# A change to a kernel

A Trainium2 kernel in Tile for eight cores. Each change is traced through the code before it is run; then its result is given, and at the end why.

## The inputs

From the reference program:

~~~python
kernel_name = 'mk_prb_d1_jaxref_r8_7d6433'
~~~

The reference program's inputs, by name, type and shape, before any split over the cores:

~~~text
L0_attn_x: bfloat16 [8, 512, 128]
L0_attn_W_Q: bfloat16 [128, 128]
L0_attn_W_K: bfloat16 [128, 128]
L0_attn_W_V: bfloat16 [128, 128]
L0_attn_W_O: bfloat16 [128, 128]
L0_ffn_Wg: bfloat16 [8, 128]
L0_ffn_W1: bfloat16 [8, 352, 128]
L0_ffn_W2: bfloat16 [8, 128, 352]
L0_ffn_W3: bfloat16 [8, 352, 128]
~~~

## The kernel

This version passes the check below.

~~~python
import math
import numpy as np
from concourse import bass, mybir
from concourse.kernels.custom_comms.mesh import tile_mesh_allgather_device
F32 = mybir.dt.float32
I32 = mybir.dt.int32
BF16 = mybir.dt.bfloat16
AF = mybir.ActivationFunctionType
ALU = mybir.AluOpType
AX = mybir.AxisListType
NT = 4
NH = 16
HD = 8
NG = 4
NE = 8
HID = 352
CAP = 192
CH = [(0, 128), (128, 128), (256, 96)]
ALL8 = ("core_a", "core_b", "hbm")
GROUPS = [list(range(8))]
STAND = 1.3
ISQ = 1.0 / math.sqrt(HD)
def input_shard_spec():
    return {
        "L0_attn_x": (ALL8, None, None),
        "L0_ffn_W1": (ALL8, None, None),
        "L0_ffn_W2": (ALL8, None, None),
        "L0_ffn_W3": (ALL8, None, None),
    }
def rope_table():
    inv = 1.0 / 10000.0 ** (np.arange(0, HD, 2, dtype=np.float32) / HD)
    t = (4 * np.arange(128)[:, None] + np.arange(4)[None, :]).astype(np.float32)
    f = t[:, :, None] * inv[None, None, :].astype(np.float32)
    cos = np.repeat(np.cos(f), 2, axis=-1)
    sin = np.repeat(np.sin(f), 2, axis=-1)
    sin[..., 0::2] *= -1.0
    return np.stack([cos, sin], axis=1).astype(np.float32).reshape(128, 64)
def kernel(tc, ins, outs):
    nc = tc.nc
    x, out = ins["L0_attn_x"], outs[0]
    ET_ = mybir.EngineType
    with (
        tc.sbuf_pool(name="c", bufs=1) as cp,
        tc.sbuf_pool(name="w", bufs=2) as wk,
        tc.sbuf_pool(name="pt", bufs=5) as ptp,
        tc.psum_pool(name="sc", bufs=2) as scp,
        tc.psum_pool(name="av", bufs=1) as avp,
        tc.psum_pool(name="mm", bufs=3) as mmp,
        tc.manual_schedule(engines={ET_.PE, ET_.Activation}),
    ):
        V, G, S, T = nc.vector, nc.gpsimd, nc.scalar, nc.tensor
        def mm(shape, dt, name):
            return mmp.tile(shape, dt, tag="mm", name=name)
        xt = cp.tile([128, NT, 128], BF16, name="xt")
        nc.sync.dma_start(out=xt[:], in_=x[0].rearrange("(p i) d -> p i d", i=NT))
        wn = cp.tile([128, 4, 128], BF16, name="wn")
        gn = cp.tile([8, 128], BF16, name="gn")
        tab = cp.tile([128, 2, NT, HD], F32, name="tab")
        nc.sync.dma_start(out=wn[:, 0, :], in_=ins["L0_attn_W_Q"][:, :])
        nc.gpsimd.dma_start(out=wn[:, 1, :], in_=ins["L0_attn_W_K"][:, :])
        nc.sync.dma_start(out=wn[:, 2, :], in_=ins["L0_attn_W_V"][:, :])
        nc.sync.dma_start(
            out=tab[:].rearrange("p a i d -> p (a i d)"), in_=nc.inline_tensor(rope_table(), name="rope")[:, :]
        )
        nc.sync.dma_start(out=gn[:], in_=ins["L0_ffn_Wg"][:, :])
        en = cp.tile([128, 2, 3, 128], BF16, name="en")
        e2 = cp.tile([128, HID], BF16, name="e2")
        for k, nm in enumerate(["L0_ffn_W1", "L0_ffn_W3"]):
            nc.sync.dma_start(
                out=en[:, k, 0:2, :], in_=ins[nm][0, 0:256, :].rearrange("(c p) d -> p c d", p=128)
            )
            nc.sync.dma_start(out=en[0:96, k, 2, :], in_=ins[nm][0, 256:352, :])
        nc.sync.dma_start(out=e2[:], in_=ins["L0_ffn_W2"][0])
        nc.sync.dma_start(out=wn[:, 3, :], in_=ins["L0_attn_W_O"][:, :])
        ident = cp.tile([128, 128], BF16, name="ident")
        G.memset(ident[:], 0.0)
        G.affine_select(
            out=ident[:], in_=ident[:], compare_op=ALU.not_equal, fill=1.0, base=0,
            pattern=[[-1, 128]], channel_multiplier=1,
        )
        warm = cp.tile([128, 1], F32, name="warm")
        V.memset(warm[:], 0.0)
        S.activation(warm[:], warm[:], AF.Exp)
        negones = cp.tile([128, 128], BF16, name="negones")
        V.memset(negones[:], -1.0)
        qp = [cp.tile([128, NT, 4, 32], BF16, name=f"qp{g}") for g in range(NG)]
        kp = [cp.tile([128, NT, 4, 32], BF16, name=f"kp{g}") for g in range(NG)]
        QT = [cp.tile([128, 2, 512], BF16, name=f"QT{g}") for g in range(NG)]
        vaug = cp.tile([128, NT, NH, 32], BF16, name="vaug")
        twice = float(np.frombuffer(np.array([0x3F803F80], np.uint32).tobytes(), np.float32)[0])
        V.memset(kp[0][:, :, :, 24:32], -1.0)
        V.memset(qp[0][:, :, :, 24:32], 0.0)
        V.memset(vaug[:, :, :, 8:32].bitcast(F32), twice)
        mhalf = cp.tile([128, NT], F32, name="mhalf")
        G.memset(mhalf[:], -0.5)
        tri = cp.tile([128, 128], BF16, name="tri")
        G.memset(tri[:], 1.0)
        G.affine_select(
            out=tri[:], in_=tri[:], compare_op=ALU.is_ge, fill=0.0, base=0,
            pattern=[[1, 128]], channel_multiplier=-1,
        )
        G.affine_select(
            out=tri[:], in_=tri[:], compare_op=ALU.not_equal, fill=-1024.0, base=0,
            pattern=[[-1, 128]], channel_multiplier=1,
        )
        A = scp.tile([128, 2, 512], F32, tag="sc", name="A")
        B = scp.tile([128, 2, 1024], BF16, tag="sc", name="B")
        pj0 = A[:, 0, 0:256].rearrange("p (i c) -> p i c", i=NT)
        wb0 = A[:, 0, 256:320]
        pV = A[:, 1, :].rearrange("p (i c) -> p i c", i=NT)
        Av = avp.tile([128, 512], F32, tag="av", name="Av")
        def spin(n):
            for _ in range(n):
                T.matmul(Av[:, 384:512], lhsT=negones[:], rhs=negones[:], start=True, stop=True)
        spin(18)
        px = mm([128, 4, 128], BF16, "px")
        for i in range(NT):
            T.transpose(px[:, i, :], xt[:, i, :], ident[:])
        xT = cp.tile([128, NT, 128], BF16, name="xT")
        S.copy(xT[:], px[:])
        st = cp.tile([128, NT, 6], F32, name="st")
        mv = cp.tile([128, NT, 2], F32, name="mv")
        for i in range(NT):
            V.bn_stats(st[:, i, :], xt[:, i, :])
        for i in range(NT):
            V.bn_aggr(mv[:, i, :], st[:, i, :])
        rs = cp.tile([128, NT], F32, name="rs")
        rs2 = cp.tile([128, NT], F32, name="rs2")
        rs2b = cp.tile([128, NT, 128], BF16, name="rs2b")
        G.tensor_scalar(rs2[:], mv[:, :, 1], 1e-5, None, op0=ALU.add)
        G.tensor_tensor(rs[:], rs2[:], mhalf[:], op=ALU.pow)
        G.tensor_tensor(rs2[:], rs[:], rs[:], op=ALU.mult)
        G.tensor_copy(rs2b[:], rs2[:].unsqueeze(2).to_broadcast([128, NT, 128]))
        WT = cp.tile([128, 392], BF16, name="WT")
        w4 = WT[:, 0:256].rearrange("p (g k c) -> p g k c", g=4, k=2)
        pw = mm([128, 2, 128], BF16, "pw")
        spin(4)
        for k in range(2):
            T.transpose(pw[:, k, :], wn[:, k, :], ident[:])
        S.copy(w4, pw[:].rearrange("p k (g c) -> p g k c", g=4))
        wvc = cp.tile([128, 128], BF16, name="wvc")
        wvs = cp.tile([128, 1], F32, name="wvs")
        rtab = cp.tile([128, 2, NT, HD], F32, name="rtab")
        V.tensor_reduce(wvs[:], wn[:, 2, :], axis=AX.X, op=ALU.add)
        V.tensor_scalar(wvs[:], wvs[:], 1.0 / 128, None, op0=ALU.mult)
        V.tensor_scalar(wvc[:], wn[:, 2, :], wvs[:, 0:1], None, op0=ALU.subtract)
        V.tensor_tensor(
            rtab[:], tab[:], rs[:].unsqueeze(1).unsqueeze(3).to_broadcast([128, 2, NT, HD]), op=ALU.mult
        )
        wbs = cp.tile([128, 264], F32, name="wbs")
        pp = cp.tile([128, NT, 264], F32, name="pp")
        T.matmul(wb0, lhsT=negones[:], rhs=WT[:, 0:64], start=True, stop=True)
        S.copy(wbs[:, 0:64], wb0)
        for i in range(NT):
            T.matmul(pj0[:, i, :], lhsT=xT[:, i, :], rhs=WT[:, 0:64], start=True, stop=True)
        for i in range(NT):
            V.scalar_tensor_tensor(
                pp[:, i, 0:64], wbs[:, 0:64], mv[:, i, 0:1], pj0[:, i, :], op0=ALU.mult, op1=ALU.add
            )
        nq = cp.tile([128, NT, 32], F32, name="nq")
        nk = cp.tile([128, NG, NT, 4], BF16, name="nk")
        zz_ = cp.tile([128, NT, 16], F32, name="zz_")
        zi = cp.tile([128, NT, 16], I32, name="zi")
        def norms(g):
            sq = wk.tile([128, NT, 8, HD], F32, name="sq")
            P = pp[:, :, g * 64 : g * 64 + 64].rearrange("p i (h d) -> p i h d", h=8)
            o = nq[:, :, g * 8 : g * 8 + 4]
            if g == 0:
                S.activation(sq[:], P, AF.Square)
                V.tensor_reduce(nq[:, :, 0:8], sq[:], axis=AX.X, op=ALU.add)
                G.tensor_copy(nk[:, g], nq[:, :, 4:8])
                G.tensor_tensor(o, o, rs2[:].unsqueeze(2).to_broadcast([128, NT, 4]), op=ALU.mult)
                return
            G.tensor_tensor(sq[:], P, P, op=ALU.mult)
            G.tensor_tensor(sq[:, :, :, 0:4], sq[:, :, :, 0:4], sq[:, :, :, 4:8], op=ALU.add)
            G.tensor_tensor(sq[:, :, :, 0:2], sq[:, :, :, 0:2], sq[:, :, :, 2:4], op=ALU.add)
            G.tensor_tensor(nk[:, g], sq[:, :, 4:8, 0], sq[:, :, 4:8, 1], op=ALU.add)
            G.tensor_tensor(o, sq[:, :, 0:4, 0], sq[:, :, 0:4, 1], op=ALU.add)
            G.tensor_tensor(o, o, rs2[:].unsqueeze(2).to_broadcast([128, NT, 4]), op=ALU.mult)
        def ksum(g, ps):
            for i in range(NT):
                T.matmul(ps, lhsT=rs2b[:, i, :], rhs=nk[:, g, i, :], start=(i == 0), stop=(i == NT - 1))
        def standin(g, ps):
            zs = zz_[:, :, g * 4 : g * 4 + 4]
            zo = zi[:, :, g * 4 : g * 4 + 4]
            V.scalar_tensor_tensor(
                zs, nq[:, :, g * 8 : g * 8 + 4], STAND * STAND / 512,
                ps.unsqueeze(1).to_broadcast([128, NT, 4]), op0=ALU.mult, op1=ALU.mult,
            )
            V.tensor_scalar(zo, zs.bitcast(I32), 0.5, 531919360.0, op0=ALU.mult, op1=ALU.add)
            V.tensor_copy(qp[g][:, :, :, 24], zo.bitcast(F32))
        def rope(g, E):
            P = pp[:, :, g * 64 : g * 64 + 64].rearrange("p i (h d) -> p i h d", h=8)
            C = rtab[:, 0].unsqueeze(2).to_broadcast([128, NT, 8, HD])
            Sn = rtab[:, 1].unsqueeze(2).to_broadcast([128, NT, 8, HD])
            a = wk.tile([128, NT, 8, HD], F32, name="ra")
            b = wk.tile([128, NT, 8, HD], F32, name="rb")
            q = wk.tile([128, NT, 8, HD], F32, name="rq")
            E.tensor_tensor(b[:, :, :, 0::2], P[:, :, :, 1::2], Sn[:, :, :, 0::2], op=ALU.mult)
            E.tensor_tensor(b[:, :, :, 1::2], P[:, :, :, 0::2], Sn[:, :, :, 1::2], op=ALU.mult)
            E.tensor_tensor(a[:], P, C, op=ALU.mult)
            if g == 0:
                norms(0)
            E.tensor_tensor(q[:], a[:], b[:], op=ALU.add)
            D = S.copy if E is V else G.tensor_copy
            E.tensor_copy(kp[g][:, :, :, 0:8], q[:, :, 4:8, :])
            E.tensor_copy(qp[g][:, :, :, 0:8], q[:, :, 0:4, :])
            D(kp[g][:, :, :, 8:16], q[:, :, 4:8, :])
            D(qp[g][:, :, :, 16:24], q[:, :, 0:4, :])
            E.tensor_tensor(kp[g][:, :, :, 16:24], q[:, :, 4:8, :], kp[g][:, :, :, 0:8], op=ALU.subtract)
            E.tensor_tensor(qp[g][:, :, :, 8:16], q[:, :, 0:4, :], qp[g][:, :, :, 0:8], op=ALU.subtract)
        pqs = {}
        def flip(g, k):
            if k == 1:
                pqs[g] = mm([128, 2, 512], BF16, "pq")
            for i in range(NT):
                T.transpose(
                    pqs[g][:, k, i * 128 : i * 128 + 128],
                    (qp[g], kp[g])[k][:, i].rearrange("p j c -> p (j c)"), ident[:],
                )
        pvT = B[:, 1, 512:640]
        pgT = B[:, 1, 640:648]
        T.transpose(pvT, wvc[:], ident[:])
        T.transpose(pgT, gn[:], ident[0:8, 0:8])
        S.copy(WT[:, 264:392], pvT)
        S.copy(WT[:, 256:264], pgT)
        for i in range(NT):
            T.matmul(pV[:, i, :], lhsT=xT[:, i, :], rhs=WT[:, 264:392], start=True, stop=True)
        wbr = Av[:, 0:200]
        T.matmul(wbr, lhsT=negones[:], rhs=WT[:, 64:264], start=True, stop=True)
        rest = []
        for i in range(NT):
            if i % 2 == 0:
                r = mm([128, 2, 200], F32, "rest")
            rest.append(r[:, i % 2, :])
            T.matmul(rest[i], lhsT=xT[:, i, :], rhs=WT[:, 64:264], start=True, stop=True)
        ET = HID * 2 + 3 * 128
        mine = cp.tile([128, ET], BF16, name="mine")
        every = cp.tile([128, NE, ET], BF16, name="every")
        pe = [B[:, 0, 0:384], B[:, 0, 384:768], B[:, 1, 0:384]]
        for k in range(2):
            for c, (o, n) in enumerate(CH):
                T.transpose(pe[k][:, o : o + n], en[0:n, k, c, :], ident[0:n, 0:n])
        rope(0, V)
        S.copy(wbs[:, 64:264], wbr)
        flip(0, 1)
        ps0 = Av[:, 256:260]
        ksum(0, ps0)
        standin(0, ps0)
        flip(0, 0)
        S.copy(QT[0][:, 1], pqs[0][:, 1])
        V.tensor_copy(QT[0][:, 0], pqs[0][:, 0])
        for k in range(2):
            S.copy(mine[:, k * HID : k * HID + HID], pe[k][:, 0:HID])
        for i in range(NT):
            S.mul(vaug[:, i, :, 0:8], pV[:, i, :].rearrange("p (h d) -> p h d", h=NH), rs[:, i : i + 1])
        for c, (o, n) in enumerate(CH):
            T.transpose(pe[2][0:n, c * 128 : c * 128 + 128], e2[:, o : o + n], ident[:])
        S.copy(mine[:, 2 * HID : 2 * HID + 256], pe[2][:, 0:256])
        S.copy(mine[0:96, 2 * HID + 256 :], pe[2][0:96, 256:384])
        G.memset(mine[96:128, 2 * HID + 256 :], 0.0)
        tile_mesh_allgather_device(tc, every[:], mine[:], "R p f -> S p R f", replica_groups=GROUPS)
        for g in range(1, NG):
            G.memset(qp[g][:, :, :, 24:32], 0.0)
            G.memset(kp[g][:, :, :, 24:32], -1.0)
        iota = cp.tile([128, CAP], F32, name="iota")
        G.iota(iota[:], pattern=[[1, CAP]], base=0, channel_multiplier=0, allow_small_or_imprecise_dtypes=True)
        iob = cp.tile([128, CAP], BF16, name="iob")
        G.tensor_copy(iob[:], iota[:])
        ones = cp.tile([128, 128], BF16, name="ones")
        G.memset(ones[:], 1.0)
        xn = cp.tile([128, NT, 128], BF16, name="xn")
        def centre(lo, hi):
            for i in range(NT):
                V.scalar_tensor_tensor(
                    pp[:, i, lo:hi], wbs[:, lo:hi], mv[:, i, 0:1], rest[i][:, lo - 64 : hi - 64],
                    op0=ALU.mult, op1=ALU.add,
                )
        lg = cp.tile([128, NT, NE], F32, name="lg")
        m8 = cp.tile([128, NT, 8], F32, name="m8")
        sel = cp.tile([128, NT, NE], BF16, name="sel")
        posf = cp.tile([128, NT, NE], F32, name="posf")
        ex = cp.tile([128, NT, NE], F32, name="ex")
        cwb = cp.tile([128, NT, NE], BF16, name="cwb")
        z1 = cp.tile([128, NT], F32, name="z1")
        z2 = cp.tile([128, NT], F32, name="z2")
        pos = {}
        def route_a():
            V.tensor_tensor(lg[:], pp[:, :, 256:264], rs[:].unsqueeze(2).to_broadcast([128, NT, NE]), op=ALU.mult)
            for i in range(NT):
                V.max(m8[:, i, :], lg[:, i, :])
            V.tensor_tensor(sel[:], lg[:], m8[:, :, 1:2].to_broadcast([128, NT, NE]), op=ALU.is_ge)
            V.tensor_tensor(ex[:], lg[:], m8[:, :, 0:1].to_broadcast([128, NT, NE]), op=ALU.subtract)
        def route_b():
            p = pos[0] = mm([128, NT, NE], F32, "pos")
            T.matmul(p[:], lhsT=tri[:], rhs=sel[:], start=True, stop=False, skip_group_check=True)
            for k in range(1, NT):
                T.matmul(
                    p[:, k:NT, :], lhsT=ones[:], rhs=sel[:, 0 : NT - k, :], start=False, stop=(k == NT - 1),
                    skip_group_check=True,
                )
            S.activation(ex[:], ex[:], AF.Exp)
        def route_c():
            V.tensor_scalar(posf[:], pos[0][:], 1024.0, None, op0=ALU.add)
        def route_d():
            V.tensor_reduce(z1[:], ex[:], axis=AX.X, op=ALU.add)
            V.tensor_tensor(ex[:], sel[:], ex[:], op=ALU.mult)
            V.tensor_reduce(z2[:], ex[:], axis=AX.X, op=ALU.add)
            V.scalar_tensor_tensor(z2[:], z1[:], 1e-20, z2[:], op0=ALU.mult, op1=ALU.add)
            V.reciprocal(z2[:], z2[:])
            V.tensor_tensor(cwb[:], ex[:], z2[:].unsqueeze(2).to_broadcast([128, NT, NE]), op=ALU.mult)
        oh = cp.tile([128, NT, NE, CAP], BF16, name="oh")
        xe = cp.tile([128, 4, 2, CAP], BF16, name="xe")
        ohT = cp.tile([128, 12, 512], BF16, name="ohT")
        cws = cp.tile([128, 4, 3], F32, name="cws")
        ys = cp.tile([128, 12, 128], BF16, name="ys")
        woT = cp.tile([128, 128], BF16, name="woT")
        live = {}
        def onehot(e, E=None):
            for i in range(NT):
                (E or V).tensor_scalar(oh[:, i, e, :], iob[:], posf[:, i, e : e + 1], None, op0=ALU.is_equal)
        def ohp(i, p):
            return oh[:, i, 2 * p : 2 * p + 2, :].rearrange("p e s -> p (e s)")
        def dispatch_a(p):
            live["d", p] = t = mm([128, 2 * CAP], F32, "pxe")
            for i in range(NT):
                T.matmul(t[:], lhsT=xn[:, i, :], rhs=ohp(i, p), start=(i == 0), stop=(i == NT - 1))
        def dispatch_b(p):
            V.tensor_copy(xe[:, p].rearrange("p e s -> p (e s)"), live.pop(("d", p))[:])
        def slotw_a(ps):
            live["c"] = t = mm([128, 4, 3, 2], F32, "pcw")
            for p in ps:
                for c in range(3):
                    for i in range(NT):
                        T.matmul(
                            t[:, p, c, :], lhsT=ohp(i, p)[:, c * 128 : c * 128 + 128],
                            rhs=cwb[:, i, 2 * p : 2 * p + 2], start=(i == 0), stop=(i == NT - 1),
                        )
        def slotw_b(ps):
            t = live.pop("c")
            r = slice(ps[0], ps[-1] + 1)
            V.tensor_scalar(cws[:, r, 0], t[:, r, 0, 0], 1.0, None, op0=ALU.mult)
            V.tensor_scalar(cws[:, r, 2], t[:, r, 2, 1], 1.0, None, op0=ALU.mult)
            V.tensor_scalar(cws[0:64, r, 1], t[0:64, r, 1, 0], 1.0, None, op0=ALU.mult)
            V.tensor_scalar(cws[64:128, r, 1], t[64:128, r, 1, 1], 1.0, None, op0=ALU.mult)
        def turn_a(c0):
            live["t", c0] = t = mm([128, 2, 4, 128], BF16, "poh")
            for k in range(2):
                ch = c0 + k
                for i in range(NT):
                    T.transpose(t[:, k, i, :], ohp(i, ch // 3)[:, (ch % 3) * 128 : (ch % 3) * 128 + 128], ident[:])
        def turn_b(c0):
            V.tensor_copy(ohT[:, c0 : c0 + 2, :], live.pop(("t", c0))[:].rearrange("p k i t -> p k (i t)"))
        def wo_a():
            live["w"] = t = mm([128, 128], BF16, "pwo")
            T.transpose(t[:], wn[:, 3, :], ident[:])
        def wo_b():
            V.tensor_copy(woT[:], live.pop("w")[:])
        h3 = cp.tile([128, NE, 3, CAP], BF16, name="h3")
        hT = cp.tile([128, NE, 3, CAP], BF16, name="hT")
        def up(out_, col, e, c):
            o, n = CH[c]
            T.matmul(
                out_[0:n], lhsT=every[:, e, col + o : col + o + n], rhs=xe[:, e // 2, e % 2, :], start=True, stop=True
            )
        def gate_a(k):
            live["g", k] = t = mm([128, 2, CAP], F32, "g")
            if k < NE:
                for c in range(2):
                    up(t[:, c, :], HID, k, c)
            else:
                for j in range(2):
                    up(t[:, j, :], HID, 2 * (k - NE) + j, 2)
        def gate_b(k):
            t = live.pop(("g", k))
            if k < NE:
                V.tensor_copy(h3[:, k, 0:2, :], t[:])
            else:
                e = 2 * (k - NE)
                V.tensor_copy(h3[0:96, e : e + 2, 2, :], t[0:96])
        def silu_a(k):
            live["s", k] = t = scp.tile([128, 2, 512], F32, tag="sc", name="hs")
            if k < 4:
                for j in range(2):
                    for c in range(2):
                        up(t[:, j, c * CAP : c * CAP + CAP], 0, 2 * k + j, c)
            else:
                for j in range(4):
                    up(t[:, j // 2, (j % 2) * CAP : (j % 2) * CAP + CAP], 0, 4 * (k - 4) + j, 2)
        def silu_b(k):
            t = live.pop(("s", k))
            if k < 4:
                o, g, i = hT[:, 2 * k : 2 * k + 2, 0:2, :], h3[:, 2 * k : 2 * k + 2, 0:2, :], t[:, :, 0 : 2 * CAP]
                i = i.rearrange("p j (c s) -> p j c s", c=2)
            else:
                e = 4 * (k - 4)
                o, g, i = hT[0:96, e : e + 4, 2, :], h3[0:96, e : e + 4, 2, :], t[0:96, :, 0 : 2 * CAP]
                o = o.rearrange("p (j c) s -> p j c s", c=2)
                g = g.rearrange("p (j c) s -> p j c s", c=2)
                i = i.rearrange("p j (c s) -> p j c s", c=2)
            S.activation(o, i, AF.Silu)
            V.tensor_tensor(o, o, g, op=ALU.mult)
        def second_a(p):
            live["y", p] = y = mm([128, 3, 128], F32, "y")
            ha, hb = hT[:, 2 * p], hT[:, 2 * p + 1]
            parts = [
                (2 * p, ha, 0, 128, 0, 0),
                (2 * p, ha, 128, 64, 1, 0),
                (2 * p + 1, hb, 0, 64, 1, 64),
                (2 * p + 1, hb, 64, 128, 2, 0),
            ]
            for e, h, s0, m, slot, pos0 in parts:
                for c, (o, n) in enumerate(CH):
                    T.matmul(
                        y[pos0 : pos0 + m, slot, :], lhsT=h[0:n, c, s0 : s0 + m],
                        rhs=every[0:n, e, 2 * HID + c * 128 : 2 * HID + c * 128 + 128],
                        start=(c == 0), stop=(c == 2),
                    )
        def second_b(p):
            V.tensor_tensor(
                ys[:, 3 * p : 3 * p + 3, :], live.pop(("y", p))[:],
                cws[:, p, :].unsqueeze(2).to_broadcast([128, 3, 128]), op=ALU.mult,
            )
        def combine(i, chs):
            if "o" not in live:
                live["o"] = mm([128, NT, 128], F32, "po")
            for ch in chs:
                T.matmul(
                    live["o"][:, i, :], lhsT=ohT[:, ch, i * 128 : i * 128 + 128], rhs=ys[:, ch, :],
                    start=(i == 0 and ch == 0), stop=False, skip_group_check=True,
                )
        ctx = cp.tile([128, NT, 128], BF16, name="ctx")
        steps = [(g, kc, pr) for g in range(NG) for kc in range(NT) for pr in range(2)]
        scs, avs, pts, avb, avT = {}, {}, {}, {}, {}
        def scores(s):
            g, kc, pr = steps[s]
            sc = scs[s] = scp.tile([128, 2, 512], F32, tag="sc", name="sc")
            for jj in range(2):
                j = pr * 2 + jj
                T.matmul(
                    sc[:, jj, :],
                    lhsT=QT[g][32 * j : 32 * j + 25, 1, kc * 128 : kc * 128 + 128],
                    rhs=QT[g][32 * j : 32 * j + 25, 0, :],
                    start=True, stop=True, tile_position=(32 * j, 0),
                )
        def expo(s):
            pt = pts[s] = ptp.tile([128, 2, 512], BF16, name="pt")
            S.activation(pt[:], scs.pop(s)[:], AF.Exp, scale=ISQ)
        def values(s):
            g, kc, _ = steps[s]
            if kc == 0:
                avs[g] = avp.tile([128, 512], F32, tag="av", name="avt")
            a, b = pts.pop(s - 1), pts.pop(s)
            for j in range(4):
                T.matmul(
                    avs[g][32 * j : 32 * j + 32, :], lhsT=vaug[:, kc, g * 4 + j, :], rhs=(a, b)[j // 2][:, j % 2, :],
                    start=(kc == 0), stop=(kc == NT - 1), tile_position=(0, 32 * j), skip_group_check=True,
                )
        def norm_a(g):
            avb[g] = wk.tile([128, NT, 128], BF16, name="avb")
            V.tensor_copy(avb[g][:].rearrange("p i q -> p (i q)"), avs[g][:])
        def norm_b(g):
            avT[g] = mm([128, NT, 4, 32], BF16, "avT")
            for i in range(NT):
                T.transpose(avT[g][:, i].rearrange("p j c -> p (j c)"), avb[g][:, i, :], ident[:])
        def norm_c(g):
            rc = wk.tile([128, NT, 4], F32, name="rc")
            V.reciprocal(rc[:], avT[g][:, :, :, 8])
            V.tensor_tensor(
                ctx[:].rearrange("p i (h d) -> p i h d", h=NH)[:, :, g * 4 : g * 4 + 4, :],
                avT[g][:, :, :, 0:8], rc[:].unsqueeze(3).to_broadcast([128, NT, 4, 8]), op=ALU.mult,
            )
        plan = {s: [] for s in range(-1, 33)}
        waiting = []
        def at(s, f, g=None):
            plan[s].append((f, g))
        def run(s):
            while waiting:
                waiting.pop(0)()
            for f, g in plan[s]:
                if g is None:
                    f()
                    continue
                while len(waiting) >= LIM[0]:
                    waiting.pop(0)()
                f()
                waiting.append(g)
        LIM = [2]
        psg = {}
        def k_a(g):
            psg[g] = mm([128, 4], F32, "ps")[:]
            ksum(g, psg[g])
        def flip_b(g):
            V.tensor_copy(QT[g][:], pqs[g][:])
        def make_xn():
            for i in range(NT):
                V.tensor_scalar(
                    xn[:, i, :], xt[:, i, :], mv[:, i, 0:1], rs[:, i : i + 1], op0=ALU.subtract, op1=ALU.mult
                )
        at(4, make_xn)
        at(-1, lambda: centre(64, 128))
        at(0, lambda: (norms(1), rope(1, G)))
        at(0, lambda: centre(128, 264))
        at(1, route_a)
        at(2, route_b, route_c)
        at(3, route_d)
        for g, s in ((1, 3), (2, 10), (3, 18)):
            if g > 1:
                at(s - 6, lambda g=g: (norms(g), rope(g, G)))
            at(s, lambda g=g: k_a(g), lambda g=g: standin(g, psg[g]))
            at(s + 1, lambda g=g: (flip(g, 1), flip(g, 0)), lambda g=g: flip_b(g))
        for k in range(6):
            at(3 + k, lambda k=k: onehot(k))
        at(13, lambda: (onehot(6, G), onehot(7, G)))
        for p, s in ((0, 5), (1, 7), (2, 9), (3, 23)):
            at(s, lambda p=p: dispatch_a(p), lambda p=p: dispatch_b(p))
        for c0, s in ((0, 6), (2, 8), (4, 10), (6, 11), (8, 24), (10, 25)):
            at(s, lambda c0=c0: turn_a(c0), lambda c0=c0: turn_b(c0))
        at(9, lambda: slotw_a([0, 1, 2]), lambda: slotw_b([0, 1, 2]))
        at(24, lambda: slotw_a([3]), lambda: slotw_b([3]))
        at(12, wo_a, wo_b)
        for k, s in ((0, 13), (1, 14), (8, 15), (2, 16), (3, 17), (9, 18), (4, 20), (5, 21), (10, 22), (6, 26), (7, 27), (11, 28)):
            at(s, lambda k=k: gate_a(k), lambda k=k: gate_b(k))
        for g in range(NG - 1):
            s = g * 8 + 7
            at(s, lambda g=g: norm_a(g))
            at(s + 1, lambda g=g: norm_b(g), lambda g=g: norm_c(g))
        scores(0)
        scores(1)
        run(-1)
        for s in range(32):
            expo(s)
            if s + 2 < 32:
                scores(s + 2)
            if s % 2 == 1:
                values(s)
            run(s)
        run(32)
        while waiting:
            waiting.pop(0)()
        def second(p):
            second_a(p)
            second_b(p)
        g = NG - 1
        silu_a(0)
        silu_a(4)
        norm_a(g)
        silu_b(0)
        silu_b(4)
        norm_b(g)
        silu_a(1)
        norm_c(g)
        silu_a(2)
        silu_b(1)
        pc = mm([128, 4, 128], BF16, "pc")
        for i in range(NT):
            T.transpose(pc[:, i, :], ctx[:, i, :], ident[:])
        ctxT = cp.tile([128, NT, 128], BF16, name="ctxT")
        V.tensor_copy(ctxT[:], pc[:])
        second(0)
        silu_b(2)
        silu_a(5)
        second(1)
        silu_a(3)
        silu_b(5)
        for i in range(NT):
            combine(i, range(0, 3))
        for i in range(NT):
            T.matmul(live["o"][:, i, :], lhsT=ctxT[:, i, :], rhs=woT[:], start=False, stop=False, skip_group_check=True)
        silu_b(3)
        second(2)
        for i in range(NT):
            combine(i, range(3, 6))
        second(3)
        for i in range(NT):
            combine(i, range(6, 9))
        for i in range(NT):
            combine(i, range(9, 12))
        fin = cp.tile([128, NT, 128], BF16, name="fin")
        V.tensor_tensor(fin[:], live["o"][:], xt[:], op=ALU.add)
        full = cp.tile([128, 8, NT * 128], BF16, name="full")
        tile_mesh_allgather_device(
            tc, full[:], fin[:].rearrange("p i d -> p (i d)"), "R p f -> S p R f", replica_groups=GROUPS
        )
        nc.sync.dma_start(
            out=out[:, :, :].rearrange("b (p i) d -> p b (i d)", i=NT), in_=full[:]
        )
~~~

## The check

Each version is built for the chip and then run in the instruction-level simulator with its race detector on. The run must end, and the outputs must be finite and agree with the reference within bounds. A version can fail by a data race, a semaphore race, a deadlock, NaN or inf, wrong values, a read of memory that it has not written, or a refusal by the build. The simulator fills memory that was never written with NaN and refuses most reads of bytes that still belong to an earlier tile. Tile gives a tile its slot at its first write; tiles of one tag take their slots in the order in which the code first writes them, while other ready work may be reordered; a deadlock over slots is found when the kernel is built. The race detector takes semaphore waits and drains, with what follows from them, as order. Queue order serves between TensorE's matmuls and transposes, except in the row-tile case below; on another engine it does not order a compute instruction's write after an earlier compute instruction's read, whatever the distance. It also counts as data races, when nothing orders them, two engines on one PSUM bank and 32-partition quadrant, reads included; two matmuls from different row tiles of one tiling mode into one bank and quadrant; and two Pool instructions in which different Q7 cores both read or both write the same 16 partitions, the cores being counted from each operand's start partition. A wait on an engine's compute instruction covers its earlier compute instructions. Most reads of SBUF or PSUM bytes last written under another tensor's name are refused, padding included.

## Change 1, to the kernel above

~~~diff
--- before.py
+++ after.py
@@ -59,10 +59,6 @@
         nc.sync.dma_start(out=wn[:, 0, :], in_=ins["L0_attn_W_Q"][:, :])
         nc.gpsimd.dma_start(out=wn[:, 1, :], in_=ins["L0_attn_W_K"][:, :])
         nc.sync.dma_start(out=wn[:, 2, :], in_=ins["L0_attn_W_V"][:, :])
-        nc.sync.dma_start(
-            out=tab[:].rearrange("p a i d -> p (a i d)"), in_=nc.inline_tensor(rope_table(), name="rope")[:, :]
-        )
-        nc.sync.dma_start(out=gn[:], in_=ins["L0_ffn_Wg"][:, :])
         en = cp.tile([128, 2, 3, 128], BF16, name="en")
         e2 = cp.tile([128, HID], BF16, name="e2")
         for k, nm in enumerate(["L0_ffn_W1", "L0_ffn_W3"]):
@@ -81,6 +77,10 @@
         warm = cp.tile([128, 1], F32, name="warm")
         V.memset(warm[:], 0.0)
         S.activation(warm[:], warm[:], AF.Exp)
+        nc.scalar.dma_start(
+            out=tab[:].rearrange("p a i d -> p (a i d)"), in_=nc.inline_tensor(rope_table(), name="rope")[:, :]
+        )
+        nc.scalar.dma_start(out=gn[:], in_=ins["L0_ffn_Wg"][:, :])
         negones = cp.tile([128, 128], BF16, name="negones")
         V.memset(negones[:], -1.0)
         qp = [cp.tile([128, NT, 4, 32], BF16, name=f"qp{g}") for g in range(NG)]
@@ -149,10 +149,10 @@
         )
         wbs = cp.tile([128, 264], F32, name="wbs")
         pp = cp.tile([128, NT, 264], F32, name="pp")
+        for i in range(NT):
+            T.matmul(pj0[:, i, :], lhsT=xT[:, i, :], rhs=WT[:, 0:64], start=True, stop=True)
         T.matmul(wb0, lhsT=negones[:], rhs=WT[:, 0:64], start=True, stop=True)
         S.copy(wbs[:, 0:64], wb0)
-        for i in range(NT):
-            T.matmul(pj0[:, i, :], lhsT=xT[:, i, :], rhs=WT[:, 0:64], start=True, stop=True)
         for i in range(NT):
             V.scalar_tensor_tensor(
                 pp[:, i, 0:64], wbs[:, 0:64], mv[:, i, 0:1], pj0[:, i, :], op0=ALU.mult, op1=ALU.add
@@ -202,7 +202,10 @@
             if g == 0:
                 norms(0)
             E.tensor_tensor(q[:], a[:], b[:], op=ALU.add)
-            D = S.copy if E is V else G.tensor_copy
+            D = S.copy if g == 0 else G.tensor_copy
+            if g == 0:
+                for i in range(NT):
+                    S.mul(vaug[:, i, :, 0:8], pV[:, i, :].rearrange("p (h d) -> p h d", h=NH), rs[:, i : i + 1])
             E.tensor_copy(kp[g][:, :, :, 0:8], q[:, :, 4:8, :])
             E.tensor_copy(qp[g][:, :, :, 0:8], q[:, :, 0:4, :])
             D(kp[g][:, :, :, 8:16], q[:, :, 4:8, :])
@@ -211,11 +214,13 @@
             E.tensor_tensor(qp[g][:, :, :, 8:16], q[:, :, 0:4, :], qp[g][:, :, :, 0:8], op=ALU.subtract)
         pqs = {}
         def flip(g, k):
-            if k == 1:
-                pqs[g] = mm([128, 2, 512], BF16, "pq")
+            if k == 1 and g > 0:
+                t = mm([128, 2, 512], BF16, "pq")
+                pqs[g, 0], pqs[g, 1] = t[:, 0], t[:, 1]
+                pqs[g] = t
             for i in range(NT):
                 T.transpose(
-                    pqs[g][:, k, i * 128 : i * 128 + 128],
+                    pqs[g, k][:, i * 128 : i * 128 + 128],
                     (qp[g], kp[g])[k][:, i].rearrange("p j c -> p (j c)"), ident[:],
                 )
         pvT = B[:, 1, 512:640]
@@ -243,19 +248,19 @@
                 T.transpose(pe[k][:, o : o + n], en[0:n, k, c, :], ident[0:n, 0:n])
         rope(0, V)
         S.copy(wbs[:, 64:264], wbr)
+        pq0 = mm([128, 2, 512], BF16, "pq0")
+        pqs[0, 0], pqs[0, 1] = pq0[:, 0], Av[:, 256:512].bitcast(BF16)
         flip(0, 1)
-        ps0 = Av[:, 256:260]
+        ps0 = pq0[:, 1, 0:8].bitcast(F32)
         ksum(0, ps0)
         standin(0, ps0)
+        S.copy(QT[0][:, 1], pqs[0, 1])
+        for c, (o, n) in enumerate(CH):
+            T.transpose(pe[2][0:n, c * 128 : c * 128 + 128], e2[:, o : o + n], ident[:])
         flip(0, 0)
-        S.copy(QT[0][:, 1], pqs[0][:, 1])
-        V.tensor_copy(QT[0][:, 0], pqs[0][:, 0])
+        V.tensor_copy(QT[0][:, 0], pqs[0, 0])
         for k in range(2):
             S.copy(mine[:, k * HID : k * HID + HID], pe[k][:, 0:HID])
-        for i in range(NT):
-            S.mul(vaug[:, i, :, 0:8], pV[:, i, :].rearrange("p (h d) -> p h d", h=NH), rs[:, i : i + 1])
-        for c, (o, n) in enumerate(CH):
-            T.transpose(pe[2][0:n, c * 128 : c * 128 + 128], e2[:, o : o + n], ident[:])
         S.copy(mine[:, 2 * HID : 2 * HID + 256], pe[2][:, 0:256])
         S.copy(mine[0:96, 2 * HID + 256 :], pe[2][0:96, 256:384])
         G.memset(mine[96:128, 2 * HID + 256 :], 0.0)
@@ -499,18 +504,18 @@
                 )
         at(4, make_xn)
         at(-1, lambda: centre(64, 128))
-        at(0, lambda: (norms(1), rope(1, G)))
+        at(-1, lambda: (norms(1), rope(1, V)))
         at(0, lambda: centre(128, 264))
         at(1, route_a)
-        at(2, route_b, route_c)
-        at(3, route_d)
-        for g, s in ((1, 3), (2, 10), (3, 18)):
+        at(3, route_b, route_c)
+        at(4, route_d)
+        for g, s in ((1, 4), (2, 10), (3, 18)):
             if g > 1:
-                at(s - 6, lambda g=g: (norms(g), rope(g, G)))
+                at({2: 0, 3: 6}[g], lambda g=g: (norms(g), rope(g, G)))
             at(s, lambda g=g: k_a(g), lambda g=g: standin(g, psg[g]))
             at(s + 1, lambda g=g: (flip(g, 1), flip(g, 0)), lambda g=g: flip_b(g))
         for k in range(6):
-            at(3 + k, lambda k=k: onehot(k))
+            at(4 + k, lambda k=k: onehot(k))
         at(13, lambda: (onehot(6, G), onehot(7, G)))
         for p, s in ((0, 5), (1, 7), (2, 9), (3, 23)):
             at(s, lambda p=p: dispatch_a(p), lambda p=p: dispatch_b(p))
~~~

### Trace

1. The hunks in order.
 - Loads: `tab` and `gn` move from `nc.sync` to `nc.scalar`, after the warm-up `Exp`.
 - `pj0` matmuls move ahead of the `wb0` matmul; both lie in bank 0 of `A`.
 - `rope`: `D` is `S.copy` only for g == 0; the four `S.mul` into `vaug` move inside `rope(0, V)`.
 - `flip`: allocates its own "mm" tile only for g > 0; keys `(g, k)` hold the halves.
 - Group 0: tile `pq0` (tag "mm", 2 KiB, one bank); `pqs[0, 1]` becomes bytes 1024 to 2047 of `Av`; `ps0` becomes 16 bytes of `pq0`; the `QT[0][:, 1]` copy and the `pe[2]` transposes move up.
 - Schedule: `rope(1, V)` at -1; `route_b` at 3, `route_d` at 4; group 1 norm sum at 4 instead of 3; `rope(2)` at 0, `rope(3)` at 6; `onehot(k)` at 4+k.

2. Does the load move leave a reader without its data? `tab` is read by the `rtab` multiply and `gn` by the `pgT` transpose, both later in the code, so the dependency is tracked. The Trainium skill page on DMA allows plain copies from ACT. The Activation order is manual, but these DMAs only follow the warm-up. Closed.

3. Does the `pj0`/`wb0` swap collide? Bytes 0:1024 and 1024:1280 of bank 0 are disjoint, and every matmul is `start=True, stop=True`, so no open sum loses its bits. `S.copy(wbs[:, 0:64], wb0)` comes before the Vector reads, because those read `wbs`. Engines take the bank in turn. Closed.

4. Do the moved `S.mul` lines read `pV` too early? The `pV` matmuls are emitted before `rope(0, V)` is called, and `rs` is older still. `vaug[..., 0:8]` does not meet the memset of 8:32. Closed.

5. Is the new group 0 PSUM layout sound? `Av[:, 256:512]` is 256 fp32 = 1024 bytes = 512 bf16, matching four transposes of 128. The earlier `wbr` reader `S.copy(wbs[:, 64:264], wbr)` is emitted before `flip(0, 1)`, and the bank order is tracked within the tensor. `ps0` is 8 bf16 = 4 fp32 at byte 1024 of `pq0`, aligned. `ksum` opens with start at i = 0 and ends at i = 3 with no other TensorE write to that bank between. `flip(0, 0)` writes bytes 0:1024 afterwards; the Trainium skill's PSUM page says that a 2-byte transpose clears the bank's bits, but the sum is already finished. `standin(0, ps0)` reads first, since `flip(0, 0)` needs `qp[0][..., 24]`. No fault here.

6. Does `pe[2]` moving up overwrite something live? It covers `B[:, 1, 0:384]`; `pvT` and `pgT` sit at 512:648 and were copied out earlier. Closed.

7. Are the "mm" slots still reachable? First writes run px, pw, rest, rest, pq0, pos. The first `rest` tile's last reader is `centre(128, 264)` in run(0), before pos at step 3. At step 4 ps is live and its reader is popped at run(5); at step 5 pq and pxe are live. Never more than three tiles wait. Closed.

8. Do `onehot` and routing keep order? `route_c` waits from run(3) and is popped at the start of run(4), before `onehot(0)`. `dispatch_a(0)` at 5 needs `onehot(1)`, at 5 and inserted earlier. `dispatch_a(2)` and `slotw_a` at 9 need `onehot(5)`, at 9 and inserted earlier. `norms(2)` at 0 is inserted after `centre(128, 264)`, so its columns 128:192 exist. Each holds.

9. Does `QT[1]` get written before group 1's scores? `steps` has 8 entries a group, so step 8 is g = 1, kc = 0. The loop emits
 `expo(s)`, `scores(s + 2)`, `values(s)` when odd, then `run(s)`.
 So `scores(8)` is emitted in trip s = 6, ahead of `run(6)`. It reads `QT[g][32 * j : 32 * j + 25, 1, ...]` and `QT[g][..., 0, :]` with g = 1.
 The only writer of `QT[1]` is `flip_b(1)`: `V.tensor_copy(QT[g][:], pqs[g][:])`. It is the second function of the pair `at(s + 1, flip, flip_b)`.
 Old: s = 3, pair at 4; `flip_b(1)` is appended to `waiting` in run(4) and emitted at the latest when run(5) begins, before trip 6.
 New: s = 4, pair at 5; it is appended in run(5).

10. Can run(5) itself emit `flip_b(1)`? The loop `while len(waiting) >= LIM[0]` pops with `LIM = [2]`. At the start of run(5), `standin(1)` is popped and the list is empty. plan[5], in insertion order, is: the flip pair (list length 1 afterwards), `onehot(1)` (no second function, no pop), the `dispatch(0)` pair (the test sees 1 < 2, no pop; length 2 afterwards). No other entry falls at 5: turns start at 6, `norm_b` at 8, gates at 13. Run(5) ends with `[flip_b(1), dispatch_b(0)]`.
 Trip 6 then emits `expo(6)` and `scores(8)`, and only then `run(6)`, whose first pop is `flip_b(1)`.
 So the matmuls of `scores(8)` precede in program order every write to `QT[1]`. Dependencies come from access history, so the later copy is ordered after that read rather than before it. `QT[1]` has no memset or other writer anywhere.

11. Do the other groups have this shape? Group 2: pair at 11, `flip_b(2)` by run(12), `scores(16)` in trip 14. Group 3: pair at 19, by run(20), `scores(24)` in trip 22. Both are in time. Only group 1 lost its one step of slack.

12. Weighing: steps 2 to 8 close. Step 9 with step 10 is certain on every schedule, because TensorE order is manual and the read is traced before any write. The matmul's operands lie in bytes of a tile nobody has written, in simulated memory filled with NaN. The forecast is a read of memory never written, met at the first score matmul of group 1; NaN downstream would be its consequence, and a build stop over the unplaced tile is the lesser alternative.

Verdict before the run: it reads memory that it has not written, or goes out of bounds (chance of passing: 3 in 100).

### Result

The version read memory that it had not written, or went out of bounds.

~~~text
concourse.bass_interp.WorkerFailure: Worker process crashed during simulation: 1 (exit code 1), 4 (exit code 1), 7 (exit code 1)
Worker 1 raised RuntimeError: Attempt to read data for sbuf tensor QT1_151 (id: 24) accessed memory that's uninitialized
(The other workers' errors are in this exception's `raised`, and on stderr.)
~~~

## Trying a fix

Steps 9 and 10 found this. `QT1_151` is `QT[1]`, read by `scores(8)` in trip 6 before `flip_b(1)` leaves `waiting`; worker 1 reports it, while the lines of workers 4 and 7 are not printed. Starting group 1's norm sum at 3 queues `flip_b(1)` in time.

~~~diff
--- before.py
+++ after.py
@@ -510,5 +510,5 @@
         at(3, route_b, route_c)
         at(4, route_d)
-        for g, s in ((1, 4), (2, 10), (3, 18)):
+        for g, s in ((1, 3), (2, 10), (3, 18)):
             if g > 1:
                 at({2: 0, 3: 6}[g], lambda g=g: (norms(g), rope(g, G)))
~~~

The flip pair moves to 4, so run(5) begins by emitting `flip_b(1)`, one trip before `scores(8)`. The norm sum now shares step 3 with `route_b`: `pos` and `ps` occupy two of three "mm" slots, and both readers leave when run(4) begins, before `pq`. The rope of group 1 is already traced at -1. A fault later than the first failed read could still be hidden, but the slots and the orders recounted give none. Chance of passing: 87 in 100.

The patched version passed the check.

The pass confirms that `flip_b(1)` in `run(5)` comes early enough for `scores(8)`; the patched version was not run on a chip. The patch cures the fault. It gives up one part of the change, group 1's norm sum at 4, and restores the old start at 3. The other hunks passed together and none is proven alone. Groups 2 and 3 need no mending.

## Why change 1 failed

Tile draws dependencies from the accesses traced so far, so a write emitted after a read is ordered behind it. The rule that decides the case comes from the emission order in the code and from the check's text, which refuses a read of unwritten memory. Before the change, `(1, 3)` protected these lines. A chip would be harmed too: the matmul would take whatever bytes lie in that SBUF for group 1's first step (not run).

The trace in hindsight. The forecast was right, and steps 9 and 10 decided it.

Step 7's count holds: px, pw, rest, rest, pq0, pos are first written in that order, and `centre(128, 264)`, the last reader of the first `rest` tile, is emitted in run(0), before pos at step 3.

The message settles step 12's alternative: the program was built and the read was refused. Steps 2 to 8 are supported by the patched version, which keeps those edits apart from group 1's start and passed. No second fault showed.

To carry over. When a delayed, queued step of a hand-ordered plan is moved, recount the trip in which its write is emitted against the trip in which the first read is emitted, including the pop limit.
